# A change to a kernel

A Trainium2 kernel in Tile for eight cores. Each change is traced through the code before it is run; then its result is given, and at the end why.

## The inputs

From the reference program:

~~~python
kernel_name = 'mk_seq_preln_d1_jaxref_r4_509993'
~~~

The reference program's inputs, by name, type and shape, before any split over the cores:

~~~text
L0_attn_x: bfloat16 [4, 1024, 256]
L0_attn_qkv_w: bfloat16 [768, 256]
L0_attn_qkv_b: bfloat16 [768]
L0_attn_proj_w: bfloat16 [256, 256]
L0_attn_proj_b: bfloat16 [256]
L0_ffn_centroids: bfloat16 [8, 256]
L0_ffn_ln_g: bfloat16 [8, 256]
L0_ffn_ln_b: bfloat16 [8, 256]
L0_ffn_w1: bfloat16 [8, 1024, 256]
L0_ffn_b1: bfloat16 [8, 1024]
L0_ffn_w2: bfloat16 [8, 256, 1024]
L0_ffn_b2: bfloat16 [8, 256]
~~~

## The kernel

This version passes the check below. Parts that the changes do not touch are left out, as marked.

~~~python
import contextlib
import numpy as np
import concourse.bass as bass
import concourse.tile as tile
from concourse import mybir
from concourse.kernels.custom_comms.mesh import tile_mesh_allgather_device
from concourse.libnrt import PhysicalAddress, get_dma_mask_from_physical, logical_to_physical_core_id
BF = mybir.dt.bfloat16
F32 = mybir.dt.float32
I16 = mybir.dt.int16
I32 = mybir.dt.int32
ACTF = mybir.ActivationFunctionType
OP = mybir.AluOpType
AX = mybir.AxisListType
P = 128
D = 256
H = 16
S = 1024
# ... lines 19 to 21 left out
C = 64
WCOLS = 4360
GROUPS = [list(range(8))]
EPS = 1e-5
PRE = 4
SAFE = 4 * (70 / 72) ** 2
OVN = C + 0.5
# ... lines 29 to 39 left out
def _tables():
# ... lines 41 to 44 left out
    pos = np.arange(S, dtype=np.float64)
    ang = pos[:, None] * freqs[None, :]
    row = np.zeros((32, S))
# ... lines 48 to 54 left out
    capq = np.stack([
        np.concatenate([np.where(r <= 2 * c + p, 1.0, 0.0), csk[:, p::2], 2.0 * r + p], axis=1) for p in range(2)
# ... lines 57 to 78 left out
    consta = np.concatenate([ident, perm, dup], axis=1).astype(bf)
    constb = np.concatenate([upper, np.ones((P, P)), row0, lsel, off, ioe, hm], axis=1).astype(bf)
    slots = np.tile((np.arange(E)[:, None] * 256 + np.arange(C)[None, :]).reshape(1, -1), (P, 1)).astype(np.int16)
    return dict(csk=csk.astype(bf), capq=capq.astype(bf), consta=consta, constb=constb, slots=slots)
def kernel(tc: tile.TileContext, ins: dict, outs: list) -> None:
# ... lines 84 to 90 left out
    with contextlib.ExitStack() as es:
        cp = es.enter_context(tc.sbuf_pool(name="const", bufs=1))
        wk = es.enter_context(tc.sbuf_pool(name="work", bufs=2))
        pp = es.enter_context(tc.sbuf_pool(name="pexp", bufs=8))
        psS = es.enter_context(tc.psum_pool(name="psS", bufs=2))
        psO = es.enter_context(tc.psum_pool(name="psO", bufs=1))
        psM = es.enter_context(tc.psum_pool(name="psM", bufs=3))
        def sb(shape, dt, name, pool=cp, **kw):
            kw.setdefault("tag", name)
            return pool.tile(shape, dt, name=name, **kw)
        def M(shape=(P, 512), dt=F32):
            return psM.tile(list(shape), dt, name="M")
# ... lines 103 to 106 left out
        mhalf = sb([P, 4], F32, "mhalf")
        nc.vector.memset(mhalf[:], -0.5)
        xk = sb([P, 8, D], BF, "xk")
        xv = x[0].rearrange("(t p) d -> p t d", p=P)
        nc.sync.dma_start(out=xk[:, 0:4, :], in_=xv[:, 0:4, :])
        wq = sb([P, 6, D], BF, "wq")
# ... lines 113 to 119 left out
        w1n = sb([P, 8, D], BF, "w1n")
        nc.scalar.dma_start(out=w1n[:], in_=ins["L0_ffn_w1"][0].rearrange("(t p) d -> p t d", p=P))
        gb = sb([2, D], BF, "gb")
# ... lines 123 to 126 left out
        csk = sb([P, S], BF, "csk")
# ... lines 128 to 132 left out
        vb = sb([P, D], BF, "vb")
# ... lines 134 to 138 left out
        b2o = sb([P, D], BF, "b2o")
# ... lines 140 to 142 left out
        upper, ones, row0 = cb[:, 0:128], cb[:, 128:256], cb[:, 256:384]
        lsel, off, ioe = cb[:, 384:388], cb[:, 388:404], cb[:, 404:420]
        pw = sb([P, 2, D], BF, "pw")
        nc.sync.dma_start(out=pw[:], in_=ins["L0_attn_proj_w"].rearrange("(t p) d -> p t d", p=P))
        cen = sb([E, D], BF, "cen")
        nc.sync.dma_start(out=cen[:], in_=ins["L0_ffn_centroids"][:, :])
        xq = sb([P, 4, D], BF, "xq")
        nc.sync.dma_start(
            out=xq[:].unsqueeze(2),
            in_=x[0].rearrange("(t p two) d -> p t two d", t=4, p=P, two=2)[:, :, bass.ds(par, 1), :],
        )
        pb = sb([P, D], BF, "pb")
# ... lines 155 to 157 left out
        slots = sb([P, 512], I16, "slots")
        nc.sync.dma_start(out=slots[:], in_=T["slots"][:, :])
        v32 = sb([P, 8, H, 32], BF, "v32")
        xT = sb([P, 2, S], BF, "xT")
        xh = sb([P, 8, D], BF, "xh")
# ... lines 163 to 166 left out
        k32 = sb([P, 4, S], BF, "k32")
        q32 = sb([P, 4, Q], BF, "q32")
        wvT = sb([P, 2, D], BF, "wvT")
# ... lines 170 to 179 left out
        xqT = sb([P, 2, Q], BF, "xqT")
        cT = sb([P, 2, 16], BF, "cT")
        pbT = sb([P, 2], BF, "pbT")
        mv2 = sb([P, 4, 2], F32, "mv2")
        hat = sb([P, 4, D], BF, "hat")
        base = sb([P, 4, D], F32, "base", tag="xk")
        alpha = sb([P, 4], F32, "alpha")
        oh = sb([P, 4, 8], BF, "oh")
        pos = sb([P, 4], F32, "pos")
        sel = sb([P, 4, 512], BF, "sel", tag="w1n")
        selT = sb([P, 2, 4, 256], BF, "selT", tag="xh")
        xg = sb([P, 2, 2, 512], BF, "xg")
        ysb = sb([P, 2, 4, D], BF, "ysb", tag="w1r")
        cep = sb([P, 4, D], BF, "cep")
        fin = sb([P, 2, 512], BF, "fin")
        allf = sb([P, 8, 2, 512], BF, "allf")
        EN = mybir.EngineType
        def keep(n):
# ... lines 198 to 203 stand in the diff
                nc.vector.bn_stats(out=st[:], in_=xk[:, t, :])
                nc.vector.bn_aggr(out=mv[:, t, :], in_=st[:])
            r = sb([P, 4], F32, "l1_%d" % hf)
            nc.vector.tensor_scalar(out=r[:], in0=mv[:, 4 * hf:4 * hf + 4, 1], scalar1=EPS, scalar2=None, op0=OP.add)
            nc.gpsimd.tensor_tensor(out=r[:], in0=r[:], in1=mhalf[:], op=OP.pow)
            lnr[hf] = r
        lnr = {}
        def ln_xh(hf):
            r = lnr[hf]
            for tt in range(4):
                t = 4 * hf + tt
                nc.vector.tensor_scalar(out=xh[:, t, :], in0=xk[:, t, :], scalar1=mv[:, t, 0:1],
                                        scalar2=r[:, tt:tt + 1], op0=OP.subtract, op1=OP.mult)
        def ln_T(hf, d):
            ps = M((P, 512), BF)
            for tt in range(4):
                nc.tensor.transpose(out=ps[:, tt * P:(tt + 1) * P], in_=xh[:, 4 * hf + tt, d * P:(d + 1) * P],
                                    identity=ident)
# ... lines 222 to 225 left out
        def qkw(qk):
            ps2 = psS.tile([P, 2, 512], F32, name="S")
# ... lines 228 to 232 left out
        def qkbias():
            ps = M((P, 6), BF)
            nc.tensor.transpose(out=ps[:], in_=bq[:], identity=ident[0:6, 0:6])
            nc.vector.tensor_copy(out=bT[:], in_=ps[:])
            ps = M((P, 8))
# ... lines 238 to 243 left out
        def do_k(hf, g):
            ps = M()
# ... lines 246 to 248 left out
            nc.vector.scalar_tensor_tensor(out=k32[:, g, hf * 512:(hf + 1) * 512], in0=ps[:],
                                           scalar=bias[:, 1, g:g + 1], in1=csk[:, hf * 512:(hf + 1) * 512],
                                           op0=OP.add, op1=OP.mult)
        def do_q(hf, g):
            ps = M((P, 2, 256))
# ... lines 254 to 257 left out
            qt = wk.tile([P, 256], BF, name="qt")
            nc.vector.scalar_tensor_tensor(out=qt[:], in0=ps[:, 0, :], scalar=bias[:, 0, g:g + 1],
                                           in1=csq[:, hf * 256:(hf + 1) * 256], op0=OP.add, op1=OP.mult)
            qtmp[hf, g] = (ps, qt)
        def do_qdup(hf, g):
            ps, qt = qtmp.pop((hf, g))
            nc.tensor.matmul(out=ps[:, 1, :], lhsT=dup, rhs=qt[:], start=True, stop=True)
            nc.vector.tensor_copy(out=q32[:, g, hf * 256:(hf + 1) * 256], in_=ps[:, 1, :])
        def wv():
            ps = M((P, 2, D), BF)
# ... lines 268 to 272 left out
        def do_v(k2):
            ps = M((P, 2, D))
# ... lines 275 to 283 left out
        def w_small():
            ps = M((P, 12), BF)
# ... lines 286 to 291 left out
        def do_w(i):
            ps = M((P, 8, P), BF)
            pf = ps[:].rearrange("p a b -> p (a b)")
            if i < 2:
# ... lines 296 to 298 left out
                nc.vector.tensor_scalar(out=mine[:, i * 1024:(i + 1) * 1024], in0=pf, scalar1=gbT[:, i, 0:1],
                                        scalar2=None, op0=OP.mult)
# ... lines 301 to 308 left out
        def w_bias():
            ps = M((P, 8))
# ... lines 311 to 315 left out
            nc.vector.tensor_scalar(out=mine[:, 4096:4104], in0=b1p[:], scalar1=-1.0, scalar2=None, op0=OP.mult)
            ps = M((P, D))
# ... lines 318 to 322 left out
        def widths(hf, m):
            res = []
            o = 0
            for kt in (2 * m, 2 * m + 1):
                c0 = max(0, 64 * kt - 256 * hf)
                res.append((kt, c0, 256 - c0, o))
# ... lines 329 to 337 left out
        def do_s_(u):
            hf, g, m, pr = u
            res, W = widths(hf, m)
            ps = psS.tile([P, 2, 512], F32, name="S")
            for kt, c0, w, o in res:
                for jj in range(2):
                    j = 2 * pr + jj
# ... lines 345 to 349 left out
        def do_e_(u):
            hf, g, m, pr = u
            res, W = widths(hf, m)
            ps = stiles.pop(u)
            pt = pp.tile([P, 2, 512], BF, name="pt")
            nc.scalar.activation(out=pt[:, :, 0:W], in_=ps[:, :, 0:W], func=ACTF.Exp, scale=asc[:])
            if 2 * m >= 4 * hf:
                w0 = res[0][2]
                v = pt[:, :, 0:2 * w0].rearrange("p j (b c) -> p j b c", b=2)[:, :, :, 0:64]
                nc.gpsimd.tensor_tensor(out=v, in0=v,
                                        in1=cap.unsqueeze(1).unsqueeze(1).to_broadcast([P, 2, 2, 64]), op=OP.mult)
            ptiles[u] = pt
        otiles = {}
        def do_pv(hf, g, m):
            res, W = widths(hf, m)
            if m == 0:
                otiles[hf, g] = psO.tile([P, 512], F32, name="O")
            o_ = otiles[hf, g]
            nc.tensor.matmul(out=o_[:], lhsT=zero[:, 0:P], rhs=zero[:, 0:1].to_broadcast([P, 512]), start=(m == 0), stop=False,
                             skip_group_check=True)
            pts = [ptiles.pop((hf, g, m, pr)) for pr in range(2)]
            for kt, c0, w, o in res:
                for j in range(4):
                    nc.tensor.matmul(out=o_[32 * j:32 * j + 32, c0:256], lhsT=v32[:, kt, 4 * g + j, :],
                                     rhs=pts[j // 2][:, j % 2, o:o + w], start=False, stop=(kt == 4 * hf + 3),
                                     skip_group_check=True)
        ntmp = {}
        def norm_a(hf, g):
            o_ = otiles.pop((hf, g))
            oa = wk.tile([P, 256], BF, name="oa", bufs=5)
            nc.vector.tensor_copy(out=oa[:], in_=o_[:, 0:256])
            ntmp[hf, g] = oa
        def norm_b(hf, g):
            oa = ntmp[hf, g]
            ps = M((P, 2, 4))
            for qt in range(2):
                nc.tensor.matmul(out=ps[:, qt, :], lhsT=oa[:, qt * P:(qt + 1) * P], rhs=lsel, start=True, stop=True)
            rl = wk.tile([P, 2, 4], BF, name="rl")
            with nc.allow_low_precision("reciprocal of the softmax sum feeds a bf16 product"):
                nc.vector.reciprocal(out=rl[:], in_=ps[:])
            rx = wk.tile([P, 2, 4, 32], BF, name="rx")
            nc.vector.tensor_copy(out=rx[:], in_=rl[:].unsqueeze(3).to_broadcast([P, 2, 4, 32]))
            ntmp[hf, g] = (oa, rx)
        def norm_c(hf, g):
            oa, rx = ntmp.pop((hf, g))
            lb = M((P, 256))
# ... lines 396 to 398 left out
            nc.vector.tensor_tensor(out=attnT[:, g, hf * 256:(hf + 1) * 256], in0=oa[:], in1=lb[:], op=OP.mult)
        chl = sb([E, 2, D], BF, "chl")
        def prep_0():
            nc.gpsimd.tensor_copy(out=pwp[:, :, :, 0:16], in_=pw[:].rearrange("p t (h r) -> p t h r", r=16))
            sm = sb([E, 1], F32, "sm")
            nc.vector.tensor_reduce(out=sm[:], in_=cen[:], axis=AX.X, op=OP.add)
            nc.vector.tensor_scalar(out=sm[:], in0=sm[:], scalar1=1.0 / D, scalar2=None, op0=OP.mult)
            cc_ = sb([E, D], F32, "cc_")
# ... lines 407 to 409 left out
        def prep_T(dt):
            ps = M((P, 4, P), BF)
# ... lines 412 to 415 left out
        def prep_c():
            ps = M((P, 36), BF)
# ... lines 418 to 420 left out
                                        in_=chl[:, i, d * P:(d + 1) * P], identity=ident[0:8, 0:8])
            nc.tensor.transpose(out=ps[:, 32:34], in_=pbr[:], identity=ident[0:2, 0:2])
            nc.vector.tensor_copy(out=cT[:].rearrange("p a b -> p (a b)"), in_=ps[:, 0:32])
            nc.vector.tensor_copy(out=pbT[:], in_=ps[:, 32:34])
        def prep_cw():
            ps = M((P, 4, 8))
            for g in range(4):
                for i in range(4):
                    dt, hl = i // 2, i % 2
                    nc.tensor.matmul(out=ps[:, g, :],
                                     lhsT=pwp[:, dt, 4 * g:4 * g + 4, :].rearrange("p a b -> p (a b)"),
                                     rhs=cT[:, dt, hl * 8:hl * 8 + 8], start=(i == 0), stop=(i == 3))
            nc.vector.tensor_copy(out=projT[:, :, 256:264], in_=ps[:])
            nc.vector.tensor_tensor(out=projT[:, :, 264:272], in0=ps[:], in1=projT[:, :, 256:264], op=OP.subtract)
        def prep_x(d):
            ps = M((P, 4, P), BF)
            for t in range(4):
                nc.tensor.transpose(out=ps[:, t, :], in_=xq[:, t, d * P:(d + 1) * P], identity=ident)
# ... lines 439 to 449 stand in the diff
            nc.tensor.matmul(out=ps, lhsT=ident, rhs=xq[:, t, :], start=(i == 0), stop=False, skip_group_check=True)
            nc.tensor.matmul(out=ps, lhsT=row0, rhs=pb[:], start=False, stop=False, skip_group_check=True)
            for d in range(2):
                for k in range(2):
                    nc.tensor.matmul(out=af, lhsT=xqT[:, d, t * P:(t + 1) * P], rhs=cT[:, d, 8 * k:8 * k + 8],
                                     start=False, stop=False, skip_group_check=True)
                for k in range(2):
                    nc.tensor.matmul(out=af, lhsT=pbT[:, d:d + 1].to_broadcast([P, P]),
                                     rhs=cT[:, d, 8 * k:8 * k + 8], start=False, stop=False, skip_group_check=True)
        def proj_g(t, g):
            hf, i = t // 2, t % 2
            a = attnT[:, g, t * P:(t + 1) * P]
            for k in range(2):
                nc.tensor.matmul(out=aft[hf][:, i, :], lhsT=a, rhs=projT[:, g, 256 + 8 * k:264 + 8 * k], start=False,
                                 stop=(g == 3), skip_group_check=True)
            nc.tensor.matmul(out=x2t[hf][:, i, :], lhsT=a, rhs=projT[:, g, 0:256], start=False, stop=(g == 3),
                             skip_group_check=True)
        gt = {}
        iv = ioe.rearrange("p (t e) -> p t e", e=8)
        def gate_a(hf):
            ts = [2 * hf, 2 * hf + 1]
            mx = wk.tile([P, 2], F32, name="mx")
            nc.vector.tensor_reduce(out=mx[:], in_=aft[hf][:, 0:2, :], axis=AX.X, op=OP.max)
            sc = wk.tile([P, 2, 8], F32, name="sc")
            for i, t in enumerate(ts):
                nc.vector.scalar_tensor_tensor(out=sc[:, i, :], in0=aft[hf][:, i, :], scalar=mx[:, i:i + 1],
                                               in1=iv[:, i, :], op0=OP.is_ge, op1=OP.mult)
            fi = wk.tile([P, 2], F32, name="fi")
            nc.vector.tensor_reduce(out=fi[:], in_=sc[:], axis=AX.X, op=OP.max)
            o2 = oh[:, 2 * hf:2 * hf + 2, :]
            nc.vector.tensor_tensor(out=o2, in0=iv, in1=fi[:].unsqueeze(2).to_broadcast([P, 2, 8]), op=OP.is_equal)
            gt[hf] = mx
        def gate_s(hf):
            ts = [2 * hf, 2 * hf + 1]
            sts = []
            for t in ts:
                st = wk.tile([P, 6], F32, name="st")
                nc.vector.bn_stats(out=st[:], in_=x2t[hf][:, t % 2, :])
                sts.append(st)
# ... lines 489 to 501 stand in the diff
            nc.tensor.matmul(out=rk, lhsT=upper, rhs=o2, start=False, stop=False, skip_group_check=True)
            nc.tensor.matmul(out=rk[:, 1, :], lhsT=ones, rhs=oh[:, 2 * hf, :], start=False, stop=True,
                             skip_group_check=True)
            gt["rk", hf] = rk
        def gate_sel(hf):
            ts = [2 * hf, 2 * hf + 1]
            o2 = oh[:, 2 * hf:2 * hf + 2, :]
            rk = gt.pop(("rk", hf))
            p8 = wk.tile([P, 2, 8], F32, name="p8")
            nc.vector.tensor_tensor(out=p8[:], in0=rk, in1=o2, op=OP.mult)
            nc.vector.tensor_reduce(out=pos[:, 2 * hf:2 * hf + 2], in_=p8[:], axis=AX.X, op=OP.add)
            for t in ts:
                nc.vector.tensor_scalar(out=sel[:, t, :], in0=slots[:], scalar1=pos[:, t:t + 1], scalar2=None,
                                        op0=OP.is_equal)
        def gate_hat(hf):
            rh, nm = gt.pop(("rh", hf))
            t = 2 * hf
            nc.vector.tensor_scalar(out=hat[:, t, :], in0=x2t[hf][:, t % 2, :], scalar1=mv2[:, t, 0:1],
                                    scalar2=rh[:, 0:1], op0=OP.subtract, op1=OP.mult)
# ... lines 521 to 540 stand in the diff
                                    op1=OP.add)
        def gate_all(hf):
            gate_a(hf)
            gate_s(hf)
            gate_rank(hf)
# ... lines 546 to 561 stand in the diff
                for i in range(2):
                    nc.tensor.transpose(out=ps[:, pr, i * P:(i + 1) * P],
                                        in_=sel[:, 2 * hf + i, pr * P:(pr + 1) * P], identity=ident)
            if hf == 1:
                nc.scalar.copy(out=selT[:, hf], in_=ps[:])
# ... lines 567 to 615 stand in the diff
        asc = sb([P, 1], F32, "asc")
        gr = sb([P, 2], F32, "gr")
        def gram(qk):
            ps = M((P, 4, 32))
            for g in range(4):
                for j in range(4):
                    for d in range(2):
                        w = wT[:, d, qk, g * P + 32 * j:g * P + 32 * j + 32]
                        nc.tensor.matmul(out=ps[32 * j:32 * j + 32, g, :], lhsT=w, rhs=w, start=(d == 0),
                                         stop=(d == 1), skip_group_check=True)
            rs = wk.tile([P, 4], F32, name="rs")
            nc.vector.tensor_reduce(out=rs[:], in_=ps[:], axis=AX.X, op=OP.add, apply_absolute_value=True)
            b2 = wk.tile([P, 4], F32, name="b2")
            nc.gpsimd.tensor_tensor(out=b2[:], in0=bias[:, qk, :], in1=bias[:, qk, :], op=OP.mult)
            nc.gpsimd.tensor_tensor(out=rs[:], in0=rs[:], in1=b2[:], op=OP.add)
            nc.vector.tensor_reduce(out=gr[:, qk:qk + 1], in_=rs[:], axis=AX.X, op=OP.max)
        def gram_flag():
            g16 = wk.tile([P, 2], BF, name="g16")
            nc.vector.tensor_copy(out=g16[:], in_=gr[:])
            ps = M((P, 2, P))
            for qk in range(2):
                nc.tensor.matmul(out=ps[:, qk, :], lhsT=g16[:, qk:qk + 1].to_broadcast([P, P]), rhs=ident, start=True,
                                 stop=True)
            m2 = wk.tile([P, 2], F32, name="m2")
# ... lines 640 to 652 stand in the diff
            nc.gpsimd.tensor_tensor(out=fl[:, 1:2], in0=fl[:, 0:1], in1=fl[:, 1:2], op=OP.add)
            flags[hf] = fl
        def exact_attn(hf):
            qlim = wk.tile([P, 2], F32, name="qlim", bufs=1)
            for i in range(2):
                nc.vector.tensor_scalar(out=qlim[:, i:i + 1], in0=capq[:, 576:577], scalar1=256.0 * (2 * hf + i),
                                        scalar2=None, op0=OP.add)
            hm = wk.tile([P, 16], F32, name="hm", bufs=1)
            nc.vector.tensor_copy(out=hm[:], in_=cb[:, 420:436])
            sx = sb([P, S], F32, "sx", tag="xT")
            px = sb([P, S], BF, "px", tag="csk")
            pT = sb([P, 8, P], BF, "pT", tag="wT")
            mk = sb([P, S], F32, "mk", tag="w2n")
            kxa = sb([P, 1536], BF, "kxa", tag="wq")
            kx, ao = kxa[:, 0:1024], kxa[:, 1024:1536]
            qx = wk.tile([P, P], BF, name="qx", bufs=1)
            vx = wk.tile([P, 8, 32], BF, name="vx", bufs=1)
            sm4 = wk.tile([P, 4], F32, name="sm4", bufs=1)
            with tc.For_i(0, 2) as t:
                q0 = t * P + hf * 256
                nc.gpsimd.iota(mk[:], pattern=[[1, S]], base=0, channel_multiplier=0,
                               allow_small_or_imprecise_dtypes=True)
                nc.vector.tensor_scalar(out=mk[:], in0=mk[:], scalar1=qlim[:, bass.ds(t, 1)], scalar2=-4e9,
                                        op0=OP.is_gt, op1=OP.mult)
                with tc.For_i(0, 16) as h:
                    nc.vector.tensor_scalar(out=qx[:].unsqueeze(1), in0=q32[:, bass.ds(h // 4, 1), bass.ds(q0, P)],
                                            scalar1=hm[:, bass.ds(h, 1)], scalar2=None, op0=OP.mult)
                    nc.vector.tensor_copy(out=kx.unsqueeze(1), in_=k32[:, bass.ds(h // 4, 1), :])
                    nc.vector.tensor_copy(out=vx[:].unsqueeze(2), in_=v32[:, :, bass.ds(h, 1), :])
                    ps = psS.tile([P, 2, 512], F32, name="S")
                    for c in range(2):
                        nc.tensor.matmul(out=ps[:, c, :], lhsT=qx[:], rhs=kx[:, c * 512:(c + 1) * 512], start=True,
                                         stop=True)
                    nc.vector.tensor_tensor(out=sx[:], in0=ps[:].rearrange("p a b -> p (a b)"), in1=mk[:], op=OP.add)
                    nc.vector.tensor_reduce(out=sm4[:, 0:1], in_=sx[:], axis=AX.X, op=OP.max)
                    nc.vector.tensor_scalar(out=sm4[:, 1:2], in0=sm4[:, 0:1], scalar1=-0.25, scalar2=None,
                                            op0=OP.mult)
                    nc.scalar.activation(out=px[:], in_=sx[:], func=ACTF.Exp, bias=sm4[:, 1:2], scale=0.25)
# ... lines 691 to 711 stand in the diff
        def exact_ffn(hf):
            ts = (2 * hf, 2 * hf + 1)
# ... lines 714 to 720 stand in the diff
                                        identity=ident)
            nc.vector.tensor_copy(out=hT[:], in_=ps[:])
            hx = wk.tile([P, 256], BF, name="hx", bufs=1)
            nb = wk.tile([P, 1], F32, name="nb", bufs=1)
            yx = sb([P, 2, D], F32, "yx", tag="w2n")
            ohf = wk.tile([P, 2], F32, name="ohf", bufs=1)
            with tc.For_i(0, E) as e:
                nc.vector.tensor_copy(out=yx[:], in_=every[:, bass.ds(e, 1), 4104:4360].to_broadcast([P, 2, D]))
                nc.vector.tensor_copy(out=ohf[:].unsqueeze(2), in_=oh[:, ts[0]:ts[0] + 2, bass.ds(e, 1)])
# ... lines 730 to 742 stand in the diff
                    nc.vector.tensor_tensor(out=yx[:], in0=yx[:], in1=py[:], op=OP.add)
                for i in range(2):
# ... lines 745 to 752 stand in the diff
            va = nc.values_load(fl[0:1, 1:2], engines=ENG, skip_runtime_bounds_check_because="only compared")
            with tc.If(va > 0):
                vs = nc.values_load(fl[0:1, 0:1], engines=ENG, skip_runtime_bounds_check_because="only compared")
                with tc.If(vs > 0):
                    exact_attn(hf)
                exact_ffn(hf)
        from collections import deque
        fq = deque()
        done = set()
        def add(cost, fn, *a, tag=None):
            fq.append((cost, fn, a, tag))
        def run1():
            c, fn, a, tag = fq.popleft()
            fn(*a)
            done.add(tag)
            return c
        def pump(b):
# ... lines 770 to 778 left out
        units = [(0, g, m, pr) for g in range(4) for m in range(2) for pr in range(2)]
        units += [(1, g, m, pr) for g in range(4) for m in range(4) for pr in range(2)]
        cc = es.enter_context(tc.collective(replica_groups=GROUPS, shared_outs=[every[:], allf[:]], sems=3))
        with tc.manual_schedule(engines={EN.PE, EN.Activation, EN.DVE, EN.Pool}):
# ... lines 783 to 791 left out
            ln_xh(0)
# ... lines 793 to 800 left out
            do_w(0)
# ... lines 802 to 806 left out
            do_qdup(0, 1)
            done.add(("qk", 0, 1))
            do_v(0)
            do_v(1)
            done.add("vA")
            nc.gpsimd.memset(pwp[:], 0.0)
            ln_stats(1)
            prep_0()
        with contextlib.nullcontext():
            def gath():
                inc = cc.remote_dma_broadcast_einops(every[:], mine[:], remote_sem=cc.sems[2],
                                                     repeat="R p f -> S p R f")
                cc.wait_inc(cc.sems[2], inc, acquire=[every[:]])
            def qk(hf, g):
                add(.22, do_q, hf, g)
                add(.45, do_k, hf, g)
                add(.11, do_qdup, hf, g, tag=("qk", hf, g))
# ... lines 824 to 842 stand in the diff
            add(.22, prep_T, 0)
            add(.22, prep_T, 1)
            norm(0, 2)
            add(.1, prep_c)
            add(.2, prep_x, 0)
            add(.2, prep_x, 1)
            norm(0, 3)
            add(.3, prep_cw)
            qk(1, 2)
            for t in range(2):
                add(.3, proj_pre, t)
                for gg in range(4):
                    add(.11, proj_g, t, gg)
# ... lines 856 to 862 stand in the diff
            for d in range(2):
# ... lines 864 to 870 stand in the diff
                    add(1.1, ffn2, 0, e // 2 - 1)
            pend = []
            def flush(k):
                while len(pend) > k:
                    hf, g, m = pend.pop(0)
                    if hf == 0 and g == 0:
                        need("vA")
                    if hf == 1 and g == 0 and m == 2:
                        need("vB")
                    do_pv(hf, g, m)
                    if m == (1 if hf == 0 else 3):
                        norm_a(hf, g)
                        if hf == 1 and g < 3:
                            i = min(1, len(fq))
                            fq.insert(i, (.1, norm_b, (hf, g), None))
                            fq.insert(min(i + 2, len(fq)), (.1, norm_c, (hf, g), ("norm", hf, g)))
            for n, u in enumerate(units):
                do_e(u)
                if n == 16:
                    flush(0)
                if n + 2 < len(units):
                    v = units[n + 2]
                    if v[2] == 0 and v[3] == 0 and v[:2] != (0, 0):
                        need(("qk", v[0], v[1]))
                    do_s(v)
                if u[3] == 1:
                    pend.append(u[:3])
                    flush(1)
                pump(.35)
            with tc.high_priority():
# ... lines 901 to 964 stand in the diff
                    cc.remote_dma(allf[:, rank, hf, :], fin[:, hf, :], remote_sem=cc.sems[hf], pid=pa.pnc,
                                  routing_id=pa.rid, dma_engine_mask=get_dma_mask_from_physical(arm.pa.phys, dst))
~~~

## The check

Each version is built for the chip and then run in the instruction-level simulator with its race detector on. The run must end, and the outputs must be finite and agree with the reference within bounds. A version can fail by a data race, a semaphore race, a deadlock, NaN or inf, wrong values, a read of memory that it has not written, or a refusal by the build. The simulator fills memory that was never written with NaN and refuses most reads of bytes that still belong to an earlier tile. Tile gives a tile its slot at its first write; tiles of one tag take their slots in the order in which the code first writes them, while other ready work may be reordered; a deadlock over slots is found when the kernel is built. The race detector takes semaphore waits and drains, with what follows from them, as order. Queue order serves between TensorE's matmuls and transposes, except in the row-tile case below; on another engine it does not order a compute instruction's write after an earlier compute instruction's read, whatever the distance. It also counts as data races, when nothing orders them, two engines on one PSUM bank and 32-partition quadrant, reads included; two matmuls from different row tiles of one tiling mode into one bank and quadrant; and two Pool instructions in which different Q7 cores both read or both write the same 16 partitions, the cores being counted from each operand's start partition. A wait on an engine's compute instruction covers its earlier compute instructions. Most reads of SBUF or PSUM bytes last written under another tensor's name are refused, padding included.

## Change 1, to the kernel above

~~~diff
--- before.py
+++ after.py
@@ -198,6 +198,9 @@
             ps = M()
             for _ in range(n):
                 nc.tensor.matmul(out=ps[:], lhsT=zero[:, 0:P], rhs=zero[:, 0:1].to_broadcast([P, 512]), start=True, stop=True)
+        def A(kind, shape):
+            pool = {"S": psS, "O": psO, "M": psM}[kind]
+            return pool.tile(list(shape), F32, name=kind)
         def ln_stats(hf):
             for t in range(4 * hf, 4 * hf + 4):
                 st = wk.tile([P, 6], F32, name="st")
@@ -439,11 +442,11 @@
             nc.vector.tensor_copy(out=xqT[:, d, :], in_=ps[:].rearrange("p a b -> p (a b)"))
         x2t = {}
         aft = {}
-        def proj_pre(t):
+        def proj_pre(t, exact=False):
             hf, i = t // 2, t % 2
             if i == 0:
-                x2t[hf] = M((P, 2, 256)) if hf == 0 else psS.tile([P, 2, 256], F32, name="S")
-                aft[hf] = M((P, 4, 8))
+                x2t[hf] = A("S" if exact else "M", (P, 2, 256))
+                aft[hf] = A("S" if exact else "M", (P, 5, 8))
                 nc.tensor.matmul(out=aft[hf][:, 2:4, :], lhsT=ident, rhs=off.rearrange("p (t e) -> p t e", e=8),
                                  start=True, stop=False, skip_group_check=True)
             ps, af = x2t[hf][:, i, :], aft[hf][:, i, :]
@@ -489,13 +492,23 @@
             for t, st in zip(ts, sts):
                 nc.vector.bn_aggr(out=mv2[:, t, :], in_=st[:])
             var = mv2[:, 2 * hf:2 * hf + 2, 1]
-            rh = wk.tile([P, 2], F32, name="rh")
-            nc.vector.tensor_scalar(out=rh[:], in0=var, scalar1=1.0 + EPS, scalar2=EPS * EPS, op0=OP.mult, op1=OP.add)
-            nc.gpsimd.tensor_tensor(out=rh[:], in0=rh[:], in1=mhalf[:, 0:2], op=OP.pow)
+            rh = wk.tile([P, 4], F32, name="rh")
+            nc.vector.tensor_scalar(out=rh[:, 0:2], in0=var, scalar1=1.0 + EPS, scalar2=EPS * EPS, op0=OP.mult,
+                                    op1=OP.add)
+            nc.vector.tensor_scalar(out=rh[:, 2:4], in0=var, scalar1=EPS, scalar2=None, op0=OP.add)
+            nc.gpsimd.tensor_tensor(out=rh[:], in0=rh[:], in1=mhalf[:], op=OP.pow)
             nm = wk.tile([P, 2], F32, name="nm")
-            nc.gpsimd.tensor_tensor(out=nm[:], in0=mv2[:, 2 * hf:2 * hf + 2, 0], in1=rh[:], op=OP.mult)
+            nc.gpsimd.tensor_tensor(out=nm[:], in0=mv2[:, 2 * hf:2 * hf + 2, 0], in1=rh[:, 0:2], op=OP.mult)
             nc.gpsimd.tensor_scalar(out=nm[:], in0=nm[:], scalar1=-1.0, scalar2=None, op0=OP.mult)
+            rr = rh[:, 2:4]
+            mr = wk.tile([P, 2], F32, name="mr")
+            nc.gpsimd.tensor_tensor(out=mr[:], in0=mv2[:, 2 * hf:2 * hf + 2, 0], in1=rr, op=OP.mult)
+            r1 = wk.tile([P, 2], F32, name="r1")
+            nc.gpsimd.tensor_scalar(out=r1[:], in0=rr, scalar1=1.0, scalar2=None, op0=OP.add)
+            th = wk.tile([P, 2], F32, name="th")
+            nc.gpsimd.tensor_tensor(out=th[:], in0=gt.pop(hf)[:], in1=rr, op=OP.mult)
             gt["rh", hf] = rh, nm
+            gt["base", hf] = r1, mr, th
         def gate_rank(hf):
             o2 = oh[:, 2 * hf:2 * hf + 2, :]
             rk = aft[hf][:, 2:4, :]
@@ -521,20 +534,9 @@
             nc.scalar.activation(out=hat[:, t + 1, :], in_=x2t[hf][:, 1, :], func=ACTF.Identity,
                                  bias=nm[:, 1:2], scale=rh[:, 1:2])
         def gate_base(hf):
-            ts = [2 * hf, 2 * hf + 1]
-            mx = gt.pop(hf)
-            var = mv2[:, 2 * hf:2 * hf + 2, 1]
-            rr = wk.tile([P, 2], F32, name="rr")
-            nc.gpsimd.tensor_scalar(out=rr[:], in0=var, scalar1=EPS, scalar2=None, op0=OP.add)
-            nc.gpsimd.tensor_tensor(out=rr[:], in0=rr[:], in1=mhalf[:, 0:2], op=OP.pow)
-            th = wk.tile([P, 2], F32, name="th")
-            nc.gpsimd.tensor_tensor(out=th[:], in0=mx[:], in1=rr[:], op=OP.mult)
-            mr = wk.tile([P, 2], F32, name="mr")
-            nc.gpsimd.tensor_tensor(out=mr[:], in0=mv2[:, 2 * hf:2 * hf + 2, 0], in1=rr[:], op=OP.mult)
-            r1 = wk.tile([P, 2], F32, name="r1")
-            nc.gpsimd.tensor_scalar(out=r1[:], in0=rr[:], scalar1=1.0, scalar2=None, op0=OP.add)
-            for i, t in enumerate(ts):
-                nc.vector.tensor_scalar(out=base[:, t, :], in0=x2t[hf][:, t % 2, :], scalar1=r1[:, i:i + 1],
+            r1, mr, th = gt.pop(("base", hf))
+            for i, t in enumerate((2 * hf, 2 * hf + 1)):
+                nc.vector.tensor_scalar(out=base[:, t, :], in0=x2t[hf][:, i, :], scalar1=r1[:, i:i + 1],
                                         scalar2=mr[:, i:i + 1], op0=OP.mult, op1=OP.subtract)
             nc.scalar.activation(out=th[:], in_=th[:], func=ACTF.Tanh, scale=0.5)
             nc.gpsimd.tensor_scalar(out=alpha[:, 2 * hf:2 * hf + 2], in0=th[:], scalar1=0.5, scalar2=0.5, op0=OP.mult,
@@ -546,16 +548,22 @@
             gate_sel(hf)
             gate_hat(hf)
             gate_base(hf)
-        def gather(hf, d):
-            ps = M()
+        def gather_mm(hf, d, kind="M"):
+            ps = A(kind, (P, 512))
             for i in range(2):
                 t = 2 * hf + i
                 nc.tensor.matmul(out=ps[:], lhsT=hat[:, t, d * P:(d + 1) * P], rhs=sel[:, t, :],
                                  start=(i == 0), stop=(i == 1))
+            gt["g", hf, d] = ps
+        def gather_ev(hf, d):
+            ps = gt.pop(("g", hf, d))
             if hf == 1 and d == 1:
                 nc.scalar.copy(out=xg[:, hf, d, :], in_=ps[:])
             else:
                 nc.vector.tensor_copy(out=xg[:, hf, d, :], in_=ps[:])
+        def gather(hf, d):
+            gather_mm(hf, d)
+            gather_ev(hf, d)
         def mkselT(hf):
             ps = psM.tile([P, 4, 256], BF, name="M")
             for pr in range(4):
@@ -567,49 +575,59 @@
             else:
                 nc.vector.tensor_copy(out=selT[:, hf], in_=ps[:])
         hts = {}
-        def ffn1(hf, e):
-            if hf == 1 and e % 2 == 1:
-                ps = psS.tile([P, 8, C], F32, name="S")
-            else:
-                ps = M((P, 8, C))
+        def ffn1_mm(hf, e, kind="M"):
+            ps = A(kind, (P, 8, C))
             for f in range(8):
                 for d in range(2):
                     nc.tensor.matmul(out=ps[:, f, :],
                                      lhsT=every[:, e, d * 1024 + f * P:d * 1024 + (f + 1) * P],
                                      rhs=xg[:, hf, d, e * C:(e + 1) * C], start=(d == 0), stop=(d == 1))
+            hts[hf, e] = ps
+        def ffn1_ev(hf, e):
+            ps = hts[hf, e]
             ht = wk.tile([P, 8, C], BF, name="ht", bufs=4)
             nc.vector.tensor_tensor(out=ht[:], in0=ps[:],
                                     in1=every[:, e, 4096:4104].unsqueeze(2).to_broadcast([P, 8, C]), op=OP.max)
             hts[hf, e] = ht
-        def ffn2(hf, pr):
-            ps = psO.tile([P, D], F32, name="O") if hf == 1 else M((P, D))
+        def ffn1(hf, e, kind="M"):
+            ffn1_mm(hf, e, kind)
+            ffn1_ev(hf, e)
+        def ffn2_mm(hf, pr, kind="M"):
+            ps = A(kind, (P, D))
             h2 = [hts.pop((hf, 2 * pr + i)) for i in range(2)]
             for f in range(8):
                 for i in range(2):
                     nc.tensor.matmul(out=ps[64 * i:64 * i + 64, :], lhsT=h2[i][:, f, :],
                                      rhs=every[:, 2 * pr + i, 2048 + f * 256:2048 + (f + 1) * 256],
                                      start=(f == 0), stop=(f == 7), skip_group_check=True)
+            gt["y", hf, pr] = ps
+        def ffn2_ev(hf, pr):
+            ps = gt.pop(("y", hf, pr))
             nc.vector.tensor_tensor(out=ysb[:, hf, pr, :], in0=ps[:], in1=cep[:, pr, :], op=OP.add)
+        def ffn2(hf, pr, kind="M"):
+            ffn2_mm(hf, pr, kind)
+            ffn2_ev(hf, pr)
         def mkcep():
             ev = every[:, :, 4104:4360].rearrange("p (r two) d -> p two r d", two=2)
             for i in range(2):
                 nc.vector.tensor_copy(out=cep[64 * i:64 * i + 64], in_=ev[64 * i:64 * i + 64, i])
-        def combine(hf, i):
-            t = 2 * hf + i
-            ps = M((P, D))
-            for pr in range(4):
-                nc.tensor.matmul(out=ps[:], lhsT=selT[:, hf, pr, i * P:(i + 1) * P], rhs=ysb[:, hf, pr, :],
+        cps = {}
+        def comb_mm(hf, pr):
+            if pr == 0:
+                cps[hf] = [M((P, D)) for _ in range(2)]
+            for i in range(2):
+                nc.tensor.matmul(out=cps[hf][i][:], lhsT=selT[:, hf, pr, i * P:(i + 1) * P], rhs=ysb[:, hf, pr, :],
                                  start=(pr == 0), stop=(pr == 3))
-            nc.vector.scalar_tensor_tensor(out=fin[:, hf, i * D:(i + 1) * D], in0=ps[:], scalar=alpha[:, t:t + 1],
-                                           in1=base[:, t, :], op0=OP.mult, op1=OP.add)
-        def store(hf):
-            ov = out.rearrange("b (t q two) d -> b q two t d", t=4, q=P, two=2)
-            for b in range(4):
-                for p2 in range(2):
-                    c = 2 * b + p2
-                    src = fin[:, hf, :] if c == 0 else allf[:, c, hf, :]
-                    eng = nc.sync
-                    eng.dma_start(out=ov[b][:, p2, 2 * hf:2 * hf + 2, :],
+        def comb_ev(hf):
+            for i in range(2):
+                t = 2 * hf + i
+                nc.vector.scalar_tensor_tensor(out=fin[:, hf, i * D:(i + 1) * D], in0=cps[hf][i][:],
+                                               scalar=alpha[:, t:t + 1], in1=base[:, t, :], op0=OP.mult, op1=OP.add)
+        ov = out.rearrange("b (t q two) d -> b q two t d", t=4, q=P, two=2)
+        def store(hf, cs):
+            for c in cs:
+                src = fin[:, hf, :] if c == 0 else allf[:, c, hf, :]
+                nc.sync.dma_start(out=ov[c // 2][:, c % 2, 2 * hf:2 * hf + 2, :],
                                   in_=src.rearrange("p (t d) -> p t d", t=2))
         flags = {}
         atf = sb([P, 1], F32, "atf")
@@ -640,13 +658,13 @@
             nc.vector.tensor_reduce(out=m2[:], in_=ps[:], axis=AX.X, op=OP.max)
             nc.vector.tensor_tensor(out=atf[:], in0=m2[:, 0:1], in1=m2[:, 1:2], op=OP.mult)
             nc.vector.tensor_scalar(out=asc[:], in0=atf[:], scalar1=SAFE, scalar2=0.25, op0=OP.is_le, op1=OP.mult)
+        def check_mm(hf):
+            for i in range(2):
+                nc.tensor.matmul(out=aft[hf][0:1, 4, :], lhsT=ones[:, 0:1], rhs=oh[:, 2 * hf + i, :], start=False,
+                                 stop=(i == 1), skip_group_check=True)
         def check(hf):
-            ps = M((P, 8))
-            for i in range(2):
-                nc.tensor.matmul(out=ps[0:1, :], lhsT=ones[:, 0:1], rhs=oh[:, 2 * hf + i, :], start=(i == 0),
-                                 stop=(i == 1))
             mn = wk.tile([1, 1], F32, name="mn")
-            nc.vector.tensor_reduce(out=mn[:], in_=ps[0:1, :], axis=AX.X, op=OP.max)
+            nc.vector.tensor_reduce(out=mn[:], in_=aft[hf][0:1, 4, :], axis=AX.X, op=OP.max)
             fl = wk.tile([1, 2], I32, name="fl")
             nc.gpsimd.tensor_scalar(out=fl[:, 0:1], in0=asc[0:1, :], scalar1=0.125, scalar2=None, op0=OP.is_lt)
             nc.gpsimd.tensor_scalar(out=fl[:, 1:2], in0=mn[:], scalar1=OVN, scalar2=None, op0=OP.is_gt)
@@ -691,21 +709,21 @@
                     nc.vector.tensor_reduce(out=sm4[:, 2:3], in_=px[:], axis=AX.X, op=OP.add)
                     nc.vector.reciprocal(out=sm4[:, 3:4], in_=sm4[:, 2:3])
                     nc.vector.tensor_scalar(out=px[:], in0=px[:], scalar1=sm4[:, 3:4], scalar2=None, op0=OP.mult)
-                    pt_ = M((P, 8, P), BF)
+                    pt_ = psO.tile([P, 8, P], BF, name="O")
                     for kt in range(8):
                         nc.tensor.transpose(out=pt_[:, kt, :], in_=px[:, kt * P:(kt + 1) * P], identity=ident)
                     nc.scalar.copy(out=pT[:], in_=pt_[:])
-                    po = psO.tile([P, 32], F32, name="O")
+                    po = A("S", (P, 32))
                     for kt in range(8):
                         nc.tensor.matmul(out=po[:], lhsT=pT[:, kt, :], rhs=vx[:, kt, :], start=(kt == 0),
                                          stop=(kt == 7))
                     nc.vector.tensor_copy(out=ao[:, bass.ds(h * 32, 32)], in_=po[:])
-                pa = M((P, 4, P), BF)
+                pa = psO.tile([P, 4, P], BF, name="O")
                 for g in range(4):
                     nc.tensor.transpose(out=pa[:, g, :], in_=ao[:, g * P:(g + 1) * P], identity=ident)
                 nc.vector.tensor_copy(out=attnT[:, :, bass.ds(q0, P)], in_=pa[:])
             for t in (2 * hf, 2 * hf + 1):
-                proj_pre(t)
+                proj_pre(t, True)
                 for g in range(4):
                     proj_g(t, g)
             gate_all(hf)
@@ -714,7 +732,7 @@
             hT = sb([P, 2, 256], BF, "hT", tag="wq")
             acc = sb([P, 2, D], F32, "acc", tag="csk")
             nc.vector.memset(acc[:], 0.0)
-            ps = M((P, 2, 256), BF)
+            ps = psO.tile([P, 2, 256], BF, name="O")
             for d in range(2):
                 for i, t in enumerate(ts):
                     nc.tensor.transpose(out=ps[:, d, i * P:(i + 1) * P], in_=hat[:, t, d * P:(d + 1) * P],
@@ -730,13 +748,13 @@
                 with tc.For_i(0, 8) as f:
                     def ev(o, w):
                         return every[:, bass.ds(e, 1), bass.ds(o, w)].rearrange("p a b -> p (a b)")
-                    ph = M((P, 256))
+                    ph = A("O", (P, 256))
                     for d in range(2):
                         nc.tensor.matmul(out=ph[:], lhsT=ev(f * P + d * 1024, P), rhs=hT[:, d, :], start=(d == 0),
                                          stop=(d == 1))
                     nc.vector.tensor_copy(out=nb[:], in_=ev(f + 4096, 1))
                     nc.vector.tensor_scalar(out=hx[:], in0=ph[:], scalar1=nb[:], scalar2=None, op0=OP.max)
-                    py = M((P, 2, D))
+                    py = A("S", (P, 2, D))
                     for i in range(2):
                         nc.tensor.matmul(out=py[:, i, :], lhsT=hx[:, i * P:(i + 1) * P], rhs=ev(f * 256 + 2048, 256),
                                          start=True, stop=True)
@@ -745,8 +763,9 @@
                     nc.vector.scalar_tensor_tensor(out=acc[:, i, :], in0=yx[:, i, :], scalar=ohf[:, i:i + 1],
                                                    in1=acc[:, i, :], op0=OP.mult, op1=OP.add)
             for i, t in enumerate(ts):
-                nc.vector.scalar_tensor_tensor(out=fin[:, hf, i * D:(i + 1) * D], in0=acc[:, i, :],
-                                               scalar=alpha[:, t:t + 1], in1=base[:, t, :], op0=OP.mult, op1=OP.add)
+                nc.vector.scalar_tensor_tensor(out=base[:, t, :], in0=acc[:, i, :], scalar=alpha[:, t:t + 1],
+                                               in1=base[:, t, :], op0=OP.mult, op1=OP.add)
+            nc.vector.memset(alpha[:, ts[0]:ts[0] + 2], 0.0)
         def guard(hf):
             fl = flags.pop(hf)
             ENG = [EN.PE, EN.Activation, EN.DVE, EN.Pool, EN.SP]
@@ -824,19 +843,19 @@
             def norm(hf, g):
                 add(.1, norm_b, hf, g)
                 add(.1, norm_c, hf, g, tag=("norm", hf, g))
+            add(.45, do_w, 1)
+            add(.45, do_w, 2)
+            add(.45, do_w, 3)
             qk(0, 2)
-            add(.45, do_w, 1)
+            add(.5, w_bias)
+            add(0., ln_xh, 1)
             qk(0, 3)
-            add(0., ln_xh, 1)
+            add(.0, gath)
             add(.22, ln_T, 1, 0)
             add(.22, ln_T, 1, 1)
-            add(.45, do_w, 2)
             qk(1, 0)
-            add(.45, do_w, 3)
             add(.3, do_v, 2)
             add(.3, do_v, 3, tag="vB")
-            add(.5, w_bias)
-            add(.0, gath)
             norm(0, 0)
             qk(1, 1)
             norm(0, 1)
@@ -856,7 +875,9 @@
             add(.4, gate_a, 0)
             add(.0, gate_s, 0)
             add(.1, gate_rank, 0)
+            add(.0, check_mm, 0)
             add(.0, gate_sel, 0)
+            add(.0, check, 0)
             add(.0, gate_hat, 0)
             add(.0, gate_base, 0)
             qk(1, 3)
@@ -864,7 +885,6 @@
                 add(.43, gather, 0, d)
             add(.43, mkselT, 0)
             add(0., mkcep)
-            add(0., check, 0)
             for e in range(PRE):
                 add(.53, ffn1, 0, e)
                 if e % 2 and e > 2:
@@ -901,64 +921,78 @@
                 flush(0)
             while fq:
                 run1()
-        rest = []
-        for e in range(PRE, 8):
-            rest.append((ffn1, 0, e))
-            if e % 2 and e > 2:
-                rest.append((ffn2, 0, e // 2 - 1))
-        rest += [(ffn2, 0, 3), (combine, 0, 0), (combine, 0, 1)]
-        def fill(n=1):
-            for _ in range(n):
-                if rest:
-                    f, *a = rest.pop(0)
-                    f(*a)
-        with tc.manual_schedule(engines={EN.PE, EN.Activation, EN.DVE, EN.Pool}):
             for t in (2, 3):
                 proj_pre(t)
                 for gg in range(3):
                     proj_g(t, gg)
+        with tc.manual_schedule(engines={EN.PE, EN.Activation, EN.DVE, EN.Pool}):
             norm_b(1, 3)
-            fill()
             norm_c(1, 3)
-            fill()
+            guard(0)
             for t in (2, 3):
                 proj_g(t, 3)
+            ffn1_mm(0, 4, "S")
             gate_a(1)
+            gate_rank(1)
+            check_mm(1)
+            ffn1_mm(0, 5, "S")
             gate_s(1)
-            fill()
-            gate_rank(1)
             gate_sel(1)
-            fill()
+            ffn1_ev(0, 4)
+            ffn2_mm(0, 1, "O")
             gate_hat(1)
-            fill()
-            for d in range(2):
-                gather(1, d)
-            fill(2)
-            ffn1(1, 0)
+            ffn1_ev(0, 5)
+            gather_mm(1, 0, "M")
+            ffn2_ev(0, 1)
+            gather_mm(1, 1, "O")
+            gather_ev(1, 0)
+            gather_ev(1, 1)
+            ffn2_mm(0, 2, "M")
+            ffn1_mm(0, 6, "S")
+            check(1)
             gate_base(1)
-            ffn1(1, 1)
-            fill(99)
+            ffn2_ev(0, 2)
+            ffn1_ev(0, 6)
+            ffn1_mm(0, 7, "S")
+            ffn1_ev(0, 7)
+            ffn1_mm(1, 0, "S")
+            ffn1_mm(1, 1, "S")
+            ffn1_ev(1, 0)
+            ffn1_ev(1, 1)
+            ffn2_mm(0, 3, "O")
+            ffn2_ev(0, 3)
             mkselT(1)
-            check(1)
-            guard(0)
+            ffn1_mm(1, 2, "S")
             for pr in range(4):
+                comb_mm(0, pr)
+            comb_ev(0)
+            ffn1_ev(1, 2)
+            ffn1_mm(1, 3, "S")
+            ffn1_ev(1, 3)
+            ffn2_mm(1, 0, "O")
+            ffn2_ev(1, 0)
+            guard(1)
+            ks = {4: "S", 5: "S", 6: "M", 7: "S"}
+            for pr in range(1, 4):
                 if pr < 3:
-                    ffn1(1, 2 * pr + 2)
-                    ffn1(1, 2 * pr + 3)
-                ffn2(1, pr)
-            combine(1, 0)
-            combine(1, 1)
-            guard(1)
+                    for e in (2 * pr + 2, 2 * pr + 3):
+                        ffn1(1, e, ks[e])
+                ffn2_mm(1, pr, "O")
+                comb_mm(1, pr - 1)
+                ffn2_ev(1, pr)
+            comb_mm(1, 3)
+            comb_ev(1)
         for hf in range(2):
             for arm in tc.SwitchCoreId([EN.Pool, EN.SP], n=128):
                 rank = arm.logical % 8
                 if rank == 0:
+                    store(hf, [0])
                     n = 0
                     for r in range(1, 8):
                         src = logical_to_physical_core_id(arm.logical + r)
                         n += get_dma_mask_from_physical(src, arm.pa.phys).bit_count()
                     cc.wait_inc(cc.sems[hf], n, acquire=[allf[:, :, hf, :]])
-                    store(hf)
+                    store(hf, range(1, 8))
                 else:
                     dst = logical_to_physical_core_id(arm.logical - rank)
                     pa = PhysicalAddress.from_phys(dst)
~~~

### Trace

1. Hunks in order.
 - `A(kind, shape)`: F32 tiles from psS, psO or psM under tags S, O, M.
 - `proj_pre(t, exact)`: x2t/aft come from M normally and from S in the exact path; aft grows to (P,5,8).
 - `gate_s`: rh widens to [P,4]; mr, r1, th move in from `gate_base`, and rr is dropped.
 - `gather`, `ffn1`, `ffn2`, `combine` split into `_mm`/`_ev` halves; `comb_mm` keeps two M tiles per half.
 - `store(hf, cs)` takes a core list.
 - `check_mm` puts counts into `aft[hf][0:1, 4, :]`.
 - The exact path uses O and S only; `exact_ffn` updates base and zeroes alpha instead of writing fin.
 - The queue moves do_w, w_bias and gath earlier; check(0) moves earlier.
 - proj_pre(2), proj_pre(3) and proj_g for g<3 move before the last manual block.
 - The tail is rewritten, with both guards moved.
 - Rank 0 stores its own block before the wait.

2. PSUM space. An S tile of `[P, 2, 512]` F32 is 4096 bytes, two banks; two bufs make 4. O is 1 and M is 3, so 8 banks in all. Every new shape fits: (P,8,C) is 2048 bytes, the bf16 `[P, 8, P]` in O is 2048, (P,5,8) is 160. No tag grows.

3. Does `check_mm` read or accumulate onto stale bits? aft's first matmul is `out=aft[hf][:, 2:4, :], lhsT=ident ... start=True`, over all 128 partitions. The Trainium skill's PSUM page says such a matmul clears bits of the whole 2 KiB bank on the quadrants written. Columns 32 to 39 of quadrant 0 are therefore clear. Other matmuls in the bank touch columns 0 to 31. With i=0 the matmul overwrites, with i=1 it adds: the count over both tiles. The read `aft[hf][0:1, 4, :]` covers just the written row. K is 128, so no second row tile arises. DVE reads of aft and PE writes share one tensor, and Tile orders same-bank pairs.

4. `gate_s`. DVE writes `rh[:, 0:2]` and `rh[:, 2:4]`, then Pool raises all four columns with `mhalf[:]`, also [P,4]. All four are written before the read. nm uses columns 0:2; rr is 2:4. The key `gt.pop(hf)` is set by gate_a, which precedes gate_s in the queue, in `gate_all` and in the tail. Pool operands are all SBUF. `gate_hat` still takes rh[:,0:1] and rh[:,1:2]. Two bufs of r1, mr, th: the exact gate_all(0) in guard(0) ends with gate_base(0) before gate_s(1), so no third holder exists.

5. Queue order. Is something consumed before it is made? Costs ahead of `norm(0, 0)` still sum to 5.23, so norm_b(0,0) is not pumped sooner than before, and norm_a(0,0) comes from the early flushes. do_w 1 to 3 now stand ahead of qk(0,2) in the queue, harmlessly. gath follows do_w(1..3) and w_bias, and do_w(0) ran in the first block. Every visible write of mine thus precedes the broadcast. The body of w_bias and the allocation of `every` are partly left out. ln_xh(1) still precedes ln_T(1,·), and ln_stats(1) set lnr[1].

6. M slots in the queue. x2t[0] and aft[0] hold two from proj_pre(0) to gate_base(0)/check(0). Does a do_q/do_k pair fall inside, needing two more? qk(1,2) is before proj_pre(0), and qk(1,3) is after gate_base(0). The inserted norm_b and norm_c take one M each and release it. The third slot suffices.

7. Tail slots, by hand. Call M m1, m2 (x2t[1], aft[1]) and m3; S s1, s2; O o1.
 - norm_b and norm_c: m3 in turn.
 - guard(0): s1, s2, o1 free.
 - ffn1_mm(0,4) s1; (0,5) s2. ev(0,4) frees s1.
 - ffn2_mm(0,1) o1; ev(0,5) frees s2; gather_mm(1,0) m3; ffn2_ev(0,1) frees o1; gather_mm(1,1) o1. That eviction precedes every later DVE wait.
 - gather_ev(1,0) frees m3, gather_ev(1,1) on ACT frees o1.
 - ffn2_mm(0,2) m3; ffn1_mm(0,6) s1; check(1) frees m2, gate_base(1) frees m1; the two evictions free m3 and s1.
 - (0,7) s2, freed; (1,0) and (1,1) take both S and are evicted; ffn2(0,3) o1, evicted.
 - mkselT(1) one M; ffn1_mm(1,2) one S; comb_mm(0,0) the two other M.
 - comb_ev(0) frees them; (1,3) the other S; ffn2(1,0) o1, evicted.
 - guard(1): S, O free.
 - pr=1: (1,4), (1,5) S, evicted; ffn2 o1; comb_mm(1,0) two M. pr=2: (1,6) third M, evicted; (1,7) S. pr=3: o1 again.
 No wait points forward in the written order.

8. ht slots, four. e0 to e3 fill them; ffn2(0,0), in the queue, frees 0 and 1 for e4, e5. ffn2_mm(0,1) frees 2, 3 for e6, e7. ffn2_mm(0,2) precedes ev(1,0), ev(1,1); ffn2_mm(0,3) precedes ev(1,2), ev(1,3); ffn2_mm(1,0) precedes ev(1,4). `hts.pop` always receives ht, never a PSUM tile: ev(0,4) and ev(0,5) precede ffn2_mm(0,2), for instance.

9. The guards. In exact_attn, S carries ps and po, O carries pt_ then pa; x2t and aft then take the two S slots, and gate_base reads last. In exact_ffn, ps and ph are O in turn, py is S. No M is asked for while x2t[1] and aft[1] are open in guard(0). Rebinding x2t[0] in guard(0) matters to nobody after it. The reused tags xT, csk, wT, w2n belong to queue work that `while fq` has emptied, and wq to the first block. attnT columns 0:256 are rewritten, while proj_g(2,3) and proj_g(3,3) read 256:512.

10. Does comb_ev produce the exact result? base becomes acc·alpha+base and alpha becomes 0, so fin equals base while cps is finite. guard(0) precedes comb_ev(0), and guard(1) precedes comb_ev(1). If it is not taken, the old formula stands. check(0) is queued before guard(0), check(1) before guard(1); two fl bufs serve.

11. comb_mm: each i has its own bank; start at pr 0 and stop at pr 3. ysb(0,3) is written by ffn2_ev(0,3) before comb_mm(0,3); on hf 1, comb_mm(1, pr-1) follows ffn2_ev(1, pr-1). comb_ev has one PSUM input.

12. Stores. c maps to `c // 2`, `c % 2`, the old 2b+p2. Core 0 reads fin, which comb_ev writes; the other seven follow the wait that acquires allf. Output regions are disjoint.

13. Weighing. No fault is met in the printed lines. The riskiest new access is the start=False count into aft column block 4; it is closed by the start=True matmul on `aft[hf][:, 2:4, :]`. The next is slot order in the tail, closed by `ffn2_ev(0, 1)` before `gather_mm(1, 1, "O")`. Left-out allocation lines leave some doubt. The forecast is a pass.

Verdict before the run: it passes the check (chance of passing: 77 in 100).

### Result

The version passed the check.

## Why change 1 passed

A near version deadlocked:

~~~text
concourse.bass_interp.DeadlockException: Deadlock detected!
Tile M_1670 (needed by I-1609, BassTileConditionalBlock from kernel.py::773) is waiting for a slot of tag 'M' (without tag= or offset=, a tile's tag is its name) of pool 'psM' (bufs=3); only 2 of that tag's slots are held (by M_1548, M_1549), but this control-flow block can't start until as many are free as its body uses.
If the tiles on a line above must be live at the same time, raise bufs= for their tag or give some of them another tag.
Core 0, ins I-1836, InstMatmult from kernel.py::466 deadlocked waiting for instruction I-1609, BassTileConditionalBlock from kernel.py::773 to start in instruction I-1836
[cut]
~~~

From that version to this one:

~~~diff
--- before.py
+++ after.py
@@ -710,14 +710,14 @@
                     nc.vector.reciprocal(out=sm4[:, 3:4], in_=sm4[:, 2:3])
                     nc.vector.tensor_scalar(out=px[:], in0=px[:], scalar1=sm4[:, 3:4], scalar2=None, op0=OP.mult)
-                    pt_ = M((P, 8, P), BF)
+                    pt_ = psO.tile([P, 8, P], BF, name="O")
                     for kt in range(8):
                         nc.tensor.transpose(out=pt_[:, kt, :], in_=px[:, kt * P:(kt + 1) * P], identity=ident)
                     nc.scalar.copy(out=pT[:], in_=pt_[:])
-                    po = psO.tile([P, 32], F32, name="O")
+                    po = A("S", (P, 32))
                     for kt in range(8):
                         nc.tensor.matmul(out=po[:], lhsT=pT[:, kt, :], rhs=vx[:, kt, :], start=(kt == 0),
                                          stop=(kt == 7))
                     nc.vector.tensor_copy(out=ao[:, bass.ds(h * 32, 32)], in_=po[:])
-                pa = M((P, 4, P), BF)
+                pa = psO.tile([P, 4, P], BF, name="O")
                 for g in range(4):
                     nc.tensor.transpose(out=pa[:, g, :], in_=ao[:, g * P:(g + 1) * P], identity=ident)
@@ -733,5 +733,5 @@
             acc = sb([P, 2, D], F32, "acc", tag="csk")
             nc.vector.memset(acc[:], 0.0)
-            ps = M((P, 2, 256), BF)
+            ps = psO.tile([P, 2, 256], BF, name="O")
             for d in range(2):
                 for i, t in enumerate(ts):
@@ -749,5 +749,5 @@
                     def ev(o, w):
                         return every[:, bass.ds(e, 1), bass.ds(o, w)].rearrange("p a b -> p (a b)")
-                    ph = M((P, 256))
+                    ph = A("O", (P, 256))
                     for d in range(2):
                         nc.tensor.matmul(out=ph[:], lhsT=ev(f * P + d * 1024, P), rhs=hT[:, d, :], start=(d == 0),
@@ -755,5 +755,5 @@
                     nc.vector.tensor_copy(out=nb[:], in_=ev(f + 4096, 1))
                     nc.vector.tensor_scalar(out=hx[:], in0=ph[:], scalar1=nb[:], scalar2=None, op0=OP.max)
-                    py = M((P, 2, D))
+                    py = A("S", (P, 2, D))
                     for i in range(2):
                         nc.tensor.matmul(out=py[:, i, :], lhsT=hx[:, i * P:(i + 1) * P], rhs=ev(f * 256 + 2048, 256),
~~~

The place that the near version breaks is `guard(0)`. It now sits between `norm_c(1, 3)` and `proj_g(t, 3)`, inside a manual schedule that includes PE. `proj_pre(2)` has already opened `x2t[1]` and `aft[1]`, so two of the three M slots are held. They are freed only by the gate, `gate_base(1)` and `check(1)` reads, all written after the guard.

The rule comes from the message: a control-flow block "can't start until as many are free as its body uses". Whether the branch is taken at run time does not matter.

The near version's body drew `pt_`, `pa`, the `hT` transposes, `ph` and `py` from M. M_1548 and M_1549, likely those two open tiles, left one slot free, which was too few. I-1609 therefore never started, and the matmul I-1836 (likely `proj_g`'s aft matmul) waited behind it. That closes the cycle.

Here those lines read `psO.tile(...)`, `A("O", ...)` and `A("S", ...)`, and `proj_pre(t, True)` takes S, so no printed line of the body asks for M. Both S slots and the O slot are free at that point: the score tiles are evicted and `norm_a(1, 3)` has read O.

In the earlier passing kernel the body also used M, but `guard(0)` followed `gate_base(1)` and `check(1)`.

On a chip. No chip run of this version is shown, and a pass in the simulator leaves that open.

The trace in hindsight. Steps 7 and 9 decided it: "guard(0): s1, s2, o1 free", and no M requested while `x2t[1]` and `aft[1]` are open. They did not state that the block needs all its slots before it starts, yet the occupancy they list satisfies that rule. Step 13 ranked the column-4 count of `check_mm` above this, and the near run shows that the guard is easily broken; no run shown tests that count on its own.

Recounted: 4 + 1 + 3 banks make 8, and the queue costs before `norm(0, 0)` total 5.23 both before and after. Step 5 left the body of `w_bias` and the allocation of `every` open; the pass settles that doubt for the simulator only.

To carry over. When a conditional block moves ahead of the reads that free open PSUM tiles, count for each tag the slots its whole body uses against those free at its start, even if the branch is rarely taken.
